# A change to a kernel

A Trainium2 kernel in raw Bass. Each change is traced through the code before it is run; then its result is given, and at the end why.

## The inputs

From the reference program:

~~~python
kernel_name = 'mk_sandwich_d1_jaxref_r4_343e3b'
_drawn_inputs = setup_inputs
def setup_inputs(seed: int=0):
    np.random.seed(seed)
    _w = jnp.asarray
    def _L0_attn_setup():
        import jax, jax.numpy as jnp
        import numpy as np
        H = 16
        G = 4
        THETA = 10000.0
        def _rope(x, cos, sin):
            x0 = x[..., ::2]
            x1 = x[..., 1::2]
            r0 = x0 * cos - x1 * sin
            r1 = x0 * sin + x1 * cos
            return jnp.stack([r0, r1], axis=-1).reshape(x.shape)
        key = jax.random.key(seed)
        ks = jax.random.split(key, 5)
        B, S, D = (2, 512, 256)
        return {'x': jax.random.normal(ks[0], (B, S, D), jnp.float32), 'Wq': jax.random.normal(ks[1], (D, D), jnp.float32) * 0.02, 'Wk': jax.random.normal(ks[2], (D, D // G), jnp.float32) * 0.02, 'Wv': jax.random.normal(ks[3], (D, D // G), jnp.float32) * 0.02, 'Wo': jax.random.normal(ks[4], (D, D), jnp.float32) * 0.02}
    _L0_attn_in = _L0_attn_setup()
    def _L0_ffn_setup():
        import jax, jax.numpy as jnp
        import numpy as np
        THRESH_FACTOR = 0.7
        def ternary_quantize(w):
            delta = THRESH_FACTOR * jnp.mean(jnp.abs(w))
            return jnp.where(w > delta, 1.0, jnp.where(w < -delta, -1.0, 0.0)).astype(w.dtype)
        key = jax.random.key(seed)
        k1, k2, k3 = jax.random.split(key, 3)
        B, S, D_IN, D_OUT = (8, 1024, 256, 256)
        inp = {'input': jax.random.normal(k1, (B, S, D_IN), dtype=jnp.float32), 'weight': jax.random.normal(k2, (D_OUT, D_IN), dtype=jnp.float32) * (1.0 / np.sqrt(D_IN)), 'alpha': jnp.ones((1,), dtype=jnp.float32), 'bias': jax.random.normal(k3, (D_OUT,), dtype=jnp.float32) * (1.0 / np.sqrt(D_IN))}
        return inp
    _L0_ffn_in = _L0_ffn_setup()
    _d = {'L0_attn_x': _L0_attn_in['x'], 'L0_attn_Wq': _L0_attn_in['Wq'], 'L0_attn_Wk': _L0_attn_in['Wk'], 'L0_attn_Wv': _L0_attn_in['Wv'], 'L0_attn_Wo': _L0_attn_in['Wo'], 'L0_ffn_weight': _L0_ffn_in['weight'], 'L0_ffn_alpha': _L0_ffn_in['alpha'], 'L0_ffn_bias': _L0_ffn_in['bias']}
    _x0 = _d['L0_attn_x']
    _d['L0_attn_x'] = jax.random.normal(jax.random.fold_in(jax.random.key(seed), 1), (8, 1024, 256), dtype=_x0.dtype)
    del _x0
    return _d
def setup_inputs(seed=0):
    import zlib
    import numpy as np
    out = dict(_drawn_inputs(seed))
    spreads = {}
    factors = {'L0_attn_Wq': 3.738, 'L0_attn_Wk': 3.697, 'L0_ffn_bias': 8.0}
    for name, (base, spread) in spreads.items():
        noise = np.random.default_rng([zlib.crc32(name.encode()), seed]).standard_normal(out[name].shape)
        drawn = base * np.exp(spread * noise) if base else spread * noise
        out[name] = jnp.asarray(drawn.astype(out[name].dtype))
    for name, factor in factors.items():
        out[name] = (out[name] * factor).astype(out[name].dtype)
    return out
~~~

## The kernel

This version passes the check below. Parts that the changes do not touch are left out, as marked.

~~~python
import concourse.bass as bass
from concourse import mybir
from contextlib import ExitStack
F32 = mybir.dt.float32
F16 = mybir.dt.float16
I32 = mybir.dt.int32
ALU = mybir.AluOpType
ACT = mybir.ActivationFunctionType
AX = mybir.AxisListType
P = 128
B, S, D = 8, 1024, 256
H, HKV = 16, 4
G = H // HKV
HD = D // H
NPAIR = HD // 2
HALF = S // 2
KT = S // P
ST = HALF // P
# ... lines 19 to 34 left out
KVP = G // 2
# ... lines 36 to 38 left out
LAG = 2
# ... lines 40 to 44 left out
FOLD = 2 * G * HALF // P
# ... lines 46 to 93 left out
class Half:
    def __init__(self, b, qc, scores=True, maxima=STEPS, turned=range(1, HKV + 1), pro=None, pro1=None,
                 epi=None, late=None, rot=None, base=0, first=0, steps=STEPS, load_x=None, mom=None, normed=None, flush=True):
# ... lines 97 to 103 left out
        self.base = base
# ... lines 105 to 123 left out
        self.last = self.alone and epi is not None
# ... lines 125 to 162 left out
    def ring_free(self, n):
        return self.base + n - RING + 1
    def done(self, *job):
        return self.base + self.place[job] + 1
def sandwich_kernel(nc, x, wq, wk, wv, wo, wf, alpha, bias, rope_q, rope_k, out):
    ctx = ExitStack()
    with ctx:
        def sb(name, shape, dt):
            return ctx.enter_context(nc.sbuf_tensor(name, shape, dt))
        def sem(name):
            return ctx.enter_context(nc.semaphore(name))
# ... lines 174 to 179 left out
        probs = sb("probs", [P, PSLOTS, G, HALF], F32)
# ... lines 181 to 183 left out
        row_max = sb("row_max", [P, 2, G * ST], F32)
        max_parts = sb("max_parts", [P, 2, 2, MROWS, KVP * ST], F16)
        max_rows = sb("max_rows", [MROWS * G * ST, 2, P], F16)
# ... lines 187 to 192 left out
        cs_q = sb("cs_q", [P, 2, S], F32)
        cs_k = sb("cs_k", [P, 2, HALF], F32)
        heads = sb("heads", [P, 2, HALF], F32)
        pairs = sb("pairs", [P, DT, HALF], F32)
        sums = sb("sums", [P, DT, FOLD], F32)
        inv_sums = sb("inv_sums", [P, DT, FOLD], F32)
        inv_rows = sb("inv_rows", [P, DT, HALF], F32)
        inv_dram = nc.dram_tensor("inv_sums_dram", (DT, 2 * G, HALF), F32, kind="Internal").ap()
        attnT = sb("attnT", [P, DT, HALF], F32)
        actT = sb("actT", [P, DT, HALF], F32)
        act_parts = sb("act_parts", [P, 2, DT, HALF], F16)
        act = sb("act", [P, ST, D], F32)
        res = sb("res", [P, ST, D], F32)
        wq_in = sb("wq_in", [P, DT, D], F32)
        wk_in = sb("wk_in", [P, DT, HKV * HD], F32)
        wv_sb = sb("wv_sb", [P, DT, HKV * HD], F32)
        wq_sb = sb("wq_sb", [P, DT, 2, NPAIR, 2, NPH], F32)
        wk_sb = sb("wk_sb", [P, DT, 2, NPAIR, HKV], F32)
        wq_parts = sb("wq_parts", [P, 2, DT, 2, P], F16)
        wk_parts = sb("wk_parts", [P, 2, DT, 2, NPAIR * HKV], F16)
        wo_sb = sb("wo_sb", [P, DT, D], F32)
        wo_parts = sb("wo_parts", [P, 2, DT, D], F16)
        attn_parts = sb("attn_parts", [P, 2, DT, HALF], F16)
        wf_in = sb("wf_in", [P, DT, D], F32)
        wf_tern = sb("wf_tern", [P, DT, D], F32)
        wf_neg = sb("wf_neg", [P, DT, D], F32)
        wfT = sb("wfT", [P, DT, D], F16)
        bias_sb = sb("bias_sb", [P, D], F32)
        alpha_sb = sb("alpha_sb", [P, 1], F32)
        alpha_unit = sb("alpha_unit", [P, 1], F32)
        abs_sum = sb("abs_sum", [P, 1], F32)
        delta = sb("delta", [P, 2], F32)
        ones = sb("ones", [P, P], F32)
        ident = sb("ident", [P, P], F32)
        ident_h = sb("ident_h", [P, P], F16)
        norms = sb("norms", [P, 2], F32)
        units = sb("scale_units", [P, 2], F32)
        scales = sb("scales", [P, 2], F32)
        exp_unit = sb("exp_unit", [P, 1], F32)
        out_norms = sb("out_norms", [P, 2], F32)
        out_units = sb("out_units", [P, 2], F32)
        out_scales = sb("out_scales", [P, 2], F32)
        out_unscale = sb("out_unscale", [P, 1], F32)
        m_half = sb("m_half", [P, KT], F32)
        def stats(name, n):
            return (sb(f"{name}_bn", [P, n, 6], F32), sb(f"{name}_mv", [P, n, 2], F32),
                    sb(f"{name}_nm", [P, n], F32), sb(f"{name}_ve", [P, n], F32),
                    sb(f"{name}_rs", [P, n], F32), sem(f"{name}_joined"))
        st_x, st_a, st_y, st_f = stats("sx", KT), stats("sa", ST), stats("sy", ST), stats("sf", ST)
        ring = ctx.enter_context(nc.psum_tensor("ring", [P, RING, 512], F32))
        smax = ctx.enter_context(nc.psum_tensor("smax", [P, 2, 2, 512], F32))
        pv = ctx.enter_context(nc.psum_tensor("pv", [P, 512], F32))
        fold_out = smax[:, 0, 1, 0:2 * P]
        picked = smax[P // 2:P, 1, 0, :]
        inv_out = smax[:, 1, 1, :]
        pick_rows = wq_in[:, 0, :].rearrange("p (c j d) -> p c j d", c=ST, j=G)
        inv_fold = wq_in[:, 1, :]
        pick_q = probs[:, 2, 0, :].bitcast(F16).rearrange("p (s e b m) -> p s e b m", s=KVP, e=2, b=2)
        pick_k = probs[:, 2, 1, 0:HALF // 2].bitcast(F16).rearrange("p (a b m) -> p a b m", a=2, b=2)
        w_loaded = sem("w_loaded")
        proj_loaded = sem("proj_loaded")
        late_loaded = sem("late_loaded")
        consts = sem("consts")
        w_cols = sem("w_cols")
        w_high = sem("w_high")
        w_parted = sem("w_parted")
        x_high = sem("x_high")
        x_parted = sem("x_parted")
        w_prep = sem("w_prep")
        squared = sem("squared")
        summed = sem("summed")
        normed = sem("normed")
        rooted = sem("rooted")
        scaled = sem("scaled")
        abs_done = sem("abs_done")
        alpha_scaled = sem("alpha_scaled")
        x_loaded = sem("x_loaded")
        x_first = [sem(f"x_first{n}") for n in range(KT // XT_TILES)]
        res_loaded = sem("res_loaded")
        ring_full = sem("ring_full")
        ring_read = sem("ring_read")
        max_full = sem("max_full")
        max_read = sem("max_read")
        max_split = sem("max_split")
        max_loaded = sem("max_loaded")
        pv_step = sem("pv_step")
        heads_read = sem("heads_read")
        heads_moved = sem("heads_moved")
        inverted = sem("inverted")
        inv_stored = sem("inv_stored")
        inv_spread = sem("inv_spread")
        sums_folded = sem("sums_folded")
        sums_inverted = sem("sums_inverted")
        last_picked = sem("last_picked")
        last_paired = sem("last_paired")
        pick_made = sem("pick_made")
        inverses_out = sem("inverses_out")
        tile_scaled = sem("tile_scaled")
        v_ready = sem("v_ready")
        x_mom = sem("x_mom")
        a_mom = sem("a_mom")
        y_mom = sem("y_mom")
        f_mom = sem("f_mom")
        x_norm = sem("x_norm")
        a_norm = sem("a_norm")
        y_added = sem("y_added")
        y_norm = sem("y_norm")
        f_norm = sem("f_norm")
        act_part = sem("act_part")
# ... lines 302 to 328 left out
        def schedule(half, eng, prepare=None):
# ... lines 330 to 334 left out
            h = Half(0, 0, scores=False, turned=(0,), base=at, first=-LEAD, steps=0,
# ... lines 336 to 338 left out
            h = Half(0, 0, pro=1, mom=1, normed=1, load_x=2, base=at, flush=False)
            half(h)
            at += h.count
            for b in range(B - 2):
                h = Half(b, 1, pro1=b + 1, epi=(b, 0), late=(b - 1, 1) if b > 0 else None, rot=(b + 1, 0),
                         base=at, normed=b + 2)
                half(h)
                at += h.count
                h = Half(b + 1, 0, pro=b + 2, epi=(b, 1), late=(b, 0), rot=(b + 1, 1),
                         base=at, load_x=b + 3 if b + 3 < B else None,
# ... lines 349 to 351 left out
            h = Half(B - 2, 1, pro1=LAST, epi=(B - 2, 0), late=(B - 3, 1), rot=(LAST, 0), base=at)
            half(h)
            at += h.count
            h = Half(LAST, 0, epi=(B - 2, 1), late=(B - 2, 0), rot=(LAST, 1), base=at)
            half(h)
            at += h.count
            h = Half(LAST, 1, epi=(LAST, 0), late=(B - 2, 1), maxima=STEPS - LEAD, turned=range(1, HKV), base=at)
            half(h)
            at += h.count
            h = Half(B, 0, scores=False, maxima=0, turned=(), epi=(LAST, 1), late=(LAST, 0), base=at)
# ... lines 362 to 367 left out
        def join(eng, st, n, mom, nth):
# ... lines 369 to 375 left out
            eng.tensor_scalar(nm[:, :], mv[:, :, 0], -0.5, None, ALU.mult).then_inc(joined, 1)
            eng.tensor_scalar(ve[:, :], ve[:, :], 1.0 / D, EPS, ALU.mult, ALU.add).then_inc(joined, 1)
            eng.tensor_scalar(mv[:, :, 1], mv[:, :, 1], 0.5, None, ALU.mult).then_inc(joined, 1)
            eng.wait_ge(joined, at + 6)
            eng.tensor_tensor(mv[:, :, 1], mv[:, :, 1], mv[:, :, 1], ALU.mult).then_inc(joined, 1)
# ... lines 381 to 383 left out
        def normalise(eng, dst, src, st, tiles, norm, nth, per):
            _, _, nm, _, rs, _ = st
            eng.wait_ge(norm, RAISED + nth * per + 1)
            for t in tiles:
                eng.tensor_scalar(dst[:, t, :], src[:, t, :], nm[:, t:t + 1], rs[:, t:t + 1],
                                  ALU.add, ALU.mult).then_inc(norm, 1)
        def rotate_first_k(eng, mul, out):
            own, other = rot_in[:, 0, 0, :], rot_in[:, 0, 1, :]
            eng.wait_ge(k_swapped, 4 * 16)
            eng.tensor_tensor(mul[:, 0, :], own, cs_k[:, 0, :], ALU.mult).then_inc(rot_step, 1)
            eng.tensor_tensor(mul[:, 1, :], other, cs_k[:, 1, :], ALU.mult).then_inc(rot_step, 1)
            eng.wait_ge(rot_step, 2)
            eng.tensor_tensor(out, mul[:, 0, :], mul[:, 1, :], ALU.add).then_inc(rot_step, 1)
        def rotate_first_q(eng, h, r, op, done):
# ... lines 398 to 400 left out
            eng.wait_ge(ring_read, h.done("Q", 0, 1, 1))
            eng.tensor_tensor(rot_mul[:, 2 * r, :], even, cs[:, r, :], ALU.mult).then_inc(done, 1)
            eng.tensor_tensor(rot_mul[:, 2 * r + 1, :], odd, cs[:, 1 - r, :], ALU.mult).then_inc(done, 1)
            eng.wait_ge(done, 2)
            eng.tensor_tensor(rot_out[:, r, :], rot_mul[:, 2 * r, :], rot_mul[:, 2 * r + 1, :], op).then_inc(done, 1)
        def rotate_k(eng, h):
# ... lines 407 to 409 left out
            eng.tensor_tensor(rot_mul[:, 0, :], own, cs_k[:, 0, :], ALU.mult).then_inc(rot_step, 1)
            eng.tensor_tensor(rot_mul[:, 1, :], other, cs_k[:, 1, :], ALU.mult).then_inc(rot_step, 1)
# ... lines 412 to 415 left out
        def rotate_q(eng, h, row, a):
# ... lines 417 to 419 left out
            eng.wait_ge(ring_read, h.base)
            at_least(eng, rot_step, before)
            eng.tensor_tensor(rot_mul[:, 0, :], even, cs[:, 0, :], ALU.mult).then_inc(rot_step, 1)
            eng.tensor_tensor(rot_mul[:, 1, :], odd, cs[:, 1, :], ALU.mult).then_inc(rot_step, 1)
            eng.tensor_tensor(rot_mul[:, 2, :], even, cs[:, 1, :], ALU.mult).then_inc(rot_step, 1)
            eng.tensor_tensor(rot_mul[:, 3, :], odd, cs[:, 0, :], ALU.mult).then_inc(rot_step, 1)
# ... lines 426 to 447 left out
        def split_x(eng, h, n):
# ... lines 449 to 452 left out
            eng.wait_ge(ring_read, h.done("XT", dt, c))
            eng.wait_ge(ring_full, h.base)
# ... lines 455 to 473 left out
        def split_act(eng, h, nth, dt):
            eng.wait_ge(ring_read, h.done("HT", dt))
# ... lines 476 to 479 left out
        def add_bias(eng, h, tiles):
            for t in tiles:
                eng.wait_ge(ring_read, h.done("FF", t, 1) if h.alone else h.done("FF", t // 2 * 2, 2))
# ... lines 483 to 492 left out
        def scale_heads(eng, h, pair):
            eng.wait_ge(inv_spread, (h.pair0 + pair + 1) * 16)
            if pair < 0:
                eng.wait_ge(ring_full, h.base)
            elif h.epi is not None:
                eng.wait_ge(ring_full, h.done("WO", ST - 1, 1))
            eng.tensor_tensor(attnT[:, pair % DT, :], pairs[:, pair % DT, :], inv_rows[:, pair % DT, :], ALU.mult)\
# ... lines 500 to 521 left out
        def between(eng, h, s):
            if s in SCALED and (h.scores if SCALED[s] >= 0 else h.flush and not h.last):
# ... lines 524 to 555 left out
        def _(eng):
# ... lines 557 to 597 left out
            def swap_k(h):
                eng.wait_ge(ring_read, h.done("K"))
# ... lines 600 to 629 left out
            def spread_inverses(h, pair):
                at_least(eng, divided, h.pair0 + pair)
                eng.wait_ge(inv_stored, (h.pair0 + pair + 1) * 16)
                eng.dma_start(inv_rows[:, pair % DT, :],
                              inv_dram[pair % DT, :, :].unsqueeze(1).broadcast_to([2 * G, HD, HALF]))\
                   .then_inc(inv_spread, 16)
            def half(h):
                if h.load_x is not None and h.pro is None:
                    eng.wait_ge(ring_full, h.base)
                    load_x(h.load_x)
                if h.scores or h.flush:
                    eng.wait_ge(ring_full, h.base)
                if h.scores and h.qc == 0 and h.flush:
                    take_k(h.b, HKV - 1)
                for s in h.steps:
                    if s % KT == LAG and ((s > LAG and h.scores) or (s == LAG and h.flush and not h.last)):
# ... lines 646 to 656 left out
                    if s in INVERT and (h.scores if INVERT[s] >= 0 else h.flush and not h.last):
# ... lines 658 to 664 left out
                    if h.turns(s):
                        nxt = h.qc * HKV + s // KT + 1
                        qc, g = nxt // HKV % 2, nxt % HKV
                        eng.wait_ge(ring_read, h.done("MT", s // KT))
# ... lines 669 to 672 left out
                    if s in SPREAD and (h.scores if SPREAD[s] >= 0 else h.flush and not h.last):
                        spread_inverses(h, SPREAD[s])
                    if h.scores and h.qc == 1 and s % KT == 0 and s > 0 and h.b is not LAST:
                        eng.wait_ge(ring_full, h.done("ST", s - 1, G - 1))
# ... lines 677 to 693 left out
                elif h.pro1 is not None and not h.scores:
# ... lines 695 to 698 left out
        def _(eng):
# ... lines 700 to 704 left out
            for m in (ident, ident_h):
                eng.affine_select(out=m[:, :], in_=m[:, :], compare_op=ALU.not_equal, fill=1.0, base=0,
# ... lines 707 to 712 left out
            def make_picks():
# ... lines 714 to 728 left out
                eng.tensor_copy(pick_rows, ident[:, :].rearrange("p (c j r) -> p c j r", c=ST, j=G)[:, :, :, 0:1]
                                .broadcast_to([P, ST, G, HD])).then_inc(pick_made, 1)
            def square_out():
                eng.wait_ge(late_loaded, 4 * 16)
                eng.wait_ge(proj_loaded, 3 * 16)
                eng.tensor_tensor(attnT[:, :, 0:D], wo_sb[:, :, :], wo_sb[:, :, :], ALU.mult).then_inc(out_squared, 1)
                eng.tensor_tensor(actT[:, :, 0:HKV * HD], wv_sb[:, :, :], wv_sb[:, :, :], ALU.mult).then_inc(out_squared, 1)
# ... lines 736 to 744 left out
            def root_out():
# ... lines 746 to 750 left out
                eng.tensor_scalar(out_units[:, :], out_units[:, :], ENTRY_MOST, None, ALU.mult).then_inc(out_rooted, 1)
            def part_out():
                eng.tensor_scalar(wo_sb[:, :, :], wo_sb[:, :, :], out_scales[:, 0:1], None, ALU.mult).then_inc(wo_scaled, 1)
# ... lines 754 to 758 left out
            def take_v(h, b, g):
                eng.tensor_scalar(v_cols[:, g, :, :].rearrange("p k (c v) -> p k c v", v=2)[:, :, :, 0],
                                  v_next[:, :, g * HD:(g + 1) * HD], out_scales[:, 1:2], None, ALU.mult).then_inc(v_ready, 1)
            def half(h):
                for s in h.steps:
# ... lines 764 to 769 left out
                    if h.lead and s == PART_OUT:
                        eng.wait_ge(out_scaled, 1)
                        eng.wait_ge(ring_read, h.base)
# ... lines 773 to 778 left out
                    if h.scores and h.qc == 1 and s in V_TAKEN and h.b is not LAST:
                        eng.wait_ge(ring_read, h.done("VN"))
# ... lines 781 to 793 left out
        def _(eng):
# ... lines 795 to 802 left out
            def key_rows():
                eng.wait_ge(consts, CONSTS)
                for a in range(2):
                    eng.wait_ge(rows_full, a + 1)
                    for at in (0, SIDE):
                        eng.activation(k_rows[at:at + KROWS, 0, a * HALF:(a + 1) * HALF],
                                       smax[at:at + KROWS, 1, a, :], ACT.Copy).then_inc(k_loaded[0], 8)
            def query_rows():
                for slot in range(KVP):
                    eng.wait_ge(rows_full, 2 + slot + 1)
                    eng.activation(q_rows[0:SIDE + KROWS, 0, slot, :], smax[0:SIDE + KROWS, 0, slot, :], ACT.Copy)\
                       .then_inc(q_made, 1)
            def move(dst, src, unit=1.0):
                eng.activation(dst, src, ACT.Copy, scale=unit).then_inc(ring_read, 1)
            def columns(part):
                return (part[0] * HALF // 2, (part[0] + 1) * HALF // 2) if part else (0, HALF)
            def half(h):
                n = 0
                for s in h.steps:
# ... lines 822 to 827 left out
                    if h.last and s == LAG:
# ... lines 829 to 833 left out
                    for i, j in enumerate(JORDER):
                        if i == 2 and (s + LEAD) % KT == 0 and h.first < s <= h.maxima:
                            high_max(h, (s + LEAD) // KT - 1)
                        if h.scores:
                            eng.wait_ge(ring_full, h.done("ST", s, j))
                            eng.activation(probs[:, s % PSLOTS, j, :], ring[:, (h.base + n) % RING, :], ACT.Exp,
                                           scale=score_unit).then_inc(ring_read, 1)
                            n += 1
                        n = copy_jobs(h, h.jobs_behind(s, i), n)
            def high_max(h, g):
                nth, par = h.group0 + g, g % 2
                eng.wait_ge(max_read, (nth + 1) * G * ST)
                if h.scores:
                    eng.wait_ge(ring_full, h.done("MT", g - 3) if g >= 3 else h.base)
                rows = row_max[:, par, :].rearrange("p (r n) -> p r n", r=2)
                eng.activation(max_parts[:, par, :, 0, :], rows, ACT.Copy, scale=1.0 / ROW_UNIT).then_inc(max_split, 1)
            def copy_jobs(h, jobs, n):
                for job in jobs:
                    kind, a = job[0], job[1:]
                    src = ring[:, (h.base + n) % RING, :]
                    eng.wait_ge(ring_full, h.done(*job))
                    if kind == "MT":
                        par = (a[0] + 1) % 2
                        at_least(eng, max_loaded, (h.group0 + a[0]) * 32)
                        move(max_rows[:, par, :], src[0:MROWS * G * ST, 0:P // 2].bitcast(F16))
                    elif kind == "XT":
                        at_least(eng, x_parted, (h.pro - 1) * len(XT_JOBS))
                        move(xT[:, a[0], a[1] * HALF:(a[1] + 1) * HALF], src, X_UNIT)
                    elif kind == "K":
# ... lines 863 to 866 left out
                    elif kind == "Q":
# ... lines 868 to 871 left out
                    elif kind == "VT":
                        move(vT[:, :], src, 1.0 / X_UNIT)
                    elif kind == "VN":
# ... lines 875 to 877 left out
                    elif kind == "V":
# ... lines 879 to 881 left out
                    elif kind == "WT":
                        move(wfT[:, :, :].rearrange("p t n -> p (t n)"), src)
                    elif kind == "HT":
                        eng.activation(actT[:, a[0], :], src, ACT.Copy, scale=ACT_UNIT).then_inc(ring_read, 1)
                    elif kind == "WO":
# ... lines 887 to 889 left out
                    elif kind == "FF":
                        eng.activation(act[:, a[0]:a[0] + a[1], :].rearrange("p t n -> p (t n)"), src[:, 0:a[1] * D],
                                       ACT.Copy, scale=alpha_unit[:, 0:1])\
                           .then_inc(ring_read, 1)
# ... lines 894 to 896 left out
                nth = h.group0 + g
                eng.wait_ge(pv_step, (nth + 1) * KT)
                at_least(eng, heads_moved, (nth - 1) * 32)
                eng.activation(heads[:, g % 2, :], pv[:, :], ACT.Copy).then_inc(heads_read, 1)
            schedule(half, eng, prepare)
        @block.tensor
        def _(eng):
            eng.wait_ge(consts, CONSTS_FIRST)
            def warm(n):
                for _ in range(n):
                    eng.matmul(smax[:, 0, 0, 0:P], ident[:, :], ident[:, :], start=True, stop=True)
            warm(WARM)
            eng.wait_ge(squared, 2)
            for dt in range(DT):
                eng.matmul(smax[:, 1, 0, 0:D], ones[:, :], wf_tern[:, dt, :], start=(dt == 0), stop=(dt == DT - 1))
            for dt in range(DT):
                mm = eng.matmul(smax[:, 1, 1, 0:HKV * HD], ones[:, :], wf_neg[:, dt, 0:HKV * HD],
                                start=(dt == 0), stop=(dt == DT - 1))
            mm.then_inc(summed, 1)
            warm(WARM_BEHIND)
            eng.wait_ge(consts, CONSTS)
            def prepare(at):
                eng.wait_ge(ring_read, at)
            def maxima(h, g, part, side, c):
                nth = h.group0 + g
                at = h.qc * HKV + g
                qc, kv, row = at // HKV % 2, at % HKV, h.b + at // NGROUP
                if part == 0 and side == 1 and c == 0:
                    if h.scores or kv > 0:
                        eng.wait_ge(q_loaded[qc], (row + 1) * 16 * 2)
                    else:
                        eng.wait_ge(q_made, 1)
                    eng.wait_ge(k_loaded[kv], (row + 1) * 16 * 2)
                if part == 0 and side == 0 and c == 0 and not h.scores and kv == 0:
                    eng.wait_ge(q_made, 2)
                unit = 2 * part + 1 - side
                if c == 0:
                    at_least(eng, max_read, nth * G * ST + unit - 1)
                jp, qt = part // ST, part % ST
                at, to = side * SIDE, side * SIDE + KROWS
                mm = eng.matmul(smax[:, side, c, :],
                                q_rows[at:to, qc, kv * KVP + jp, qt * P:(qt + 1) * P],
                                k_rows[at:to, kv, c * 512:(c + 1) * 512], start=True, stop=True)
                if c == 1:
                    mm.then_inc(max_full, 1)
            def values(h, s, first, last):
                step = h.group0 * KT + s
                g, kt = s // KT % HKV, s % KT
                if first == 0:
                    if kt == 0:
                        at_least(eng, heads_read, h.group0 + s // KT)
                        if h.qc == 0:
# ... lines 949 to 954 stand in the diff
                for j in range(G):
                    mm = eng.matmul(pv[j * VCOLS:(j + 1) * VCOLS, cols], v_cols[:, g, kt, :],
                                    probs[:, s % PSLOTS, j, cols], start=(kt == 0 and first == 0),
                                    stop=(kt == KT - 1), skip_group_check=True)
                if last == 2:
                    mm.then_inc(pv_step, 1)
            def half(h):
                n = 0
                for s in h.steps:
                    g, kt = s // KT, s % KT
                    mg, mkt = (s + LEAD) // KT, (s + LEAD) % KT
                    parts = h.values_at(s) if (h.scores and s >= LAG) or (h.flush and s < LAG) else {}
                    if h.alone and h.pro is not None and s == KEY_ROWS:
                        key_rows()
                    if h.alone and h.pro is not None and s == QUERY_ROWS:
                        query_rows()
                    if h.last and s == 0:
# ... lines 972 to 983 stand in the diff
                        if s < h.maxima:
                            maxima(h, mg, mkt, 1 - i // 2, i % 2)
                        if h.lead and i % 2 == 1 and s < 2 - LEAD:
                            sum_out((s + LEAD) * 2 + i // 2)
                        if h.scores:
                            if i == 0 and kt == 0:
                                eng.wait_ge(max_loaded, (h.group0 + g + 1) * 32)
                            at_least(eng, ring_read, h.ring_free(n))
                            at, to = j % 2 * SIDE, j % 2 * SIDE + SROWS
                            eng.matmul(ring[:, (h.base + n) % RING, :],
                                       k_rows[at:to, g, kt * P:(kt + 1) * P],
                                       q_rows[at:to, h.qc, g * KVP + j // 2, :], start=True, stop=True)\
                               .then_inc(ring_full, 1)
                            n += 1
                        if i == 1:
                            n = projections(h, h.jobs_behind(s, i), n)
                        if i in parts:
                            values(h, s - LAG, *parts[i])
                        if i != 1:
                            n = projections(h, h.jobs_behind(s, i), n)
            def key_rows():
                eng.wait_ge(picks_made, 2 + 4 * NBLK)
                eng.wait_ge(parts_step, split_at(0, "K") + 2)
                for a in range(2):
                    for part in range(2):
                        mm = eng.matmul(smax[0:SIDE + KROWS, 1, a, :], pick_k[:, a, part, 0:SIDE + KROWS],
                                        k_parts[:, part, :], start=(part == 0), stop=(part == 1))
                    mm.then_inc(rows_full, 1)
            def query_rows():
                eng.wait_ge(parts_step, split_at(0, "Q0") + 2)
                for slot in range(KVP):
                    for part in range(2):
                        for e in range(2):
                            mm = eng.matmul(smax[0:SIDE + KROWS, 0, slot, :], pick_q[:, slot, e, part, 0:SIDE + KROWS],
                                            q_parts[:, part, e, 0, :], start=(part + e == 0), stop=(part + e == 2))
                    mm.then_inc(rows_full, 1)
            def sum_out(n):
                eng.wait_ge(out_squared, 2)
                dt = n % DT
                if n < DT:
                    mm = eng.matmul(pv[:, 0:D], ones[:, :], attnT[:, dt, 0:D], start=(dt == 0), stop=(dt == DT - 1))
                else:
                    mm = eng.matmul(pv[:, D:D + HKV * HD], ones[:, :], actT[:, dt, 0:HKV * HD],
                                    start=(dt == 0), stop=(dt == DT - 1))
                if n == 2 * DT - 1:
                    mm.then_inc(out_summed, 1)
            def fold_sums(h, which):
                eng.wait_ge(heads_read, h.group0 - 1 + which)
                for c in range(ST):
# ... lines 1033 to 1042 stand in the diff
            def projections(h, jobs, n):
                for job in jobs:
                    kind, a = job[0], job[1:]
                    dst = ring[:, (h.base + n) % RING, :]
                    at_least(eng, ring_read, h.ring_free(n))
                    if kind == "MT":
                        nth = h.group0 + a[0] + 1
                        par = (a[0] + 1) % 2
                        eng.wait_ge(max_split, (nth + 1) * 2)
                        mm = eng.transpose(dst[0:MROWS * G * ST, 0:P // 2].bitcast(F16),
                                           max_parts[:, par, :, :, :].rearrange("p r m n -> p (r m n)"),
                                           ident_h[:, :])
                    elif kind == "XT":
                        eng.wait_ge(x_norm, RAISED + h.pro * (KT + 1) + 1 + (a[1] + 1) * ST)
                        for t in range(ST):
                            mm = eng.transpose(dst[:, t * P:(t + 1) * P],
                                               x_in[:, a[1] * ST + t, a[0] * P:(a[0] + 1) * P],
                                               ident[:, :])
                    elif kind == "K":
                        if h.alone:
                            eng.wait_ge(w_cols, 2 * DT)
                        if h.alone and a[0] == 0:
                            eng.wait_ge(abs_done, 1)
                            eng.matmul(smax[:, 0, 1, 0:1], ones[:, :], abs_sum[:, :], start=True, stop=True).then_inc(w_prep, 1)
                        if h.alone:
                            eng.wait_ge(ring_read, h.done("XT", 1, 1))
                            products = [(wk_sb[:, dt, :, :, :].rearrange("p e i h -> p e (i h)"), xT[:, dt, :])
                                        for dt in range(DT)]
                        else:
                            eng.wait_ge(w_parted, 2)
                            eng.wait_ge(x_parted, h.pro * len(XT_JOBS))
                            products = [(wk_parts[:, wm, dt, :, :], x_parts[:, xm, dt, :])
                                        for xm, wm in PRODUCTS for dt in range(DT)]
                        first, last = (a[0] * HALF // 2, (a[0] + 1) * HALF // 2) if a else (0, HALF)
                        for k, (w, xs) in enumerate(products):
                            for half_of, eo in ((0, 0), (0, 1), (1, 0), (1, 1)):
                                tile = (half_of * 2 + eo) * NPAIR * HKV
                                mm = eng.matmul(dst[tile:tile + NPAIR * HKV, 0:last - first], w[:, eo, :],
                                                xs[:, half_of * HALF + first:half_of * HALF + last],
                                                start=(k == 0), stop=(k == len(products) - 1),
                                                skip_group_check=True)
                    elif kind == "Q" and h.alone:
                        eng.wait_ge(w_cols, 6 * DT)
                        first, last = (a[2] * HALF // 2, (a[2] + 1) * HALF // 2) if a[2:] else (0, HALF)
                        at = a[0] * HALF
                        for dt in range(DT):
                            mm = eng.matmul(dst[:, 0:last - first],
                                            wq_sb[:, dt, a[1], :, :, :].rearrange("p i r h -> p (i r h)"),
                                            xT[:, dt, at + first:at + last], start=(dt == 0), stop=(dt == DT - 1))
                    elif kind == "Q":
                        eng.wait_ge(w_parted, 2)
                        eng.wait_ge(x_parted, (h.pro1 if a[0] else h.pro) * len(XT_JOBS))
                        at = a[0] * HALF
# ... lines 1096 to 1099 left out
                    elif kind == "WT":
# ... lines 1101 to 1105 left out
                    elif kind == "VT":
# ... lines 1107 to 1111 left out
                    elif kind == "VN":
                        eng.wait_ge(ring_read, h.done("VT"))
                        for t in range(ST):
                            mm = eng.transpose(dst[:, t * P:(t + 1) * P], vT[:, t * P:(t + 1) * P], ident[:, :])
                    elif kind == "V":
# ... lines 1117 to 1124 left out
                    elif kind == "HT":
# ... lines 1126 to 1129 left out
                    elif kind == "WO":
                        if h.alone:
                            eng.wait_ge(divided, (h.epi[0] * 2 + h.epi[1] + 1) * 2 - 1)
                            eng.wait_ge(tile_scaled, a[0] + 1)
# ... lines 1134 to 1142 left out
                    elif kind == "FF":
# ... lines 1144 to 1155 left out
        def _(eng):
            def part_columns():
                for dt in range(DT):
                    for eo in range(2):
                        eng.tensor_scalar(wk_sb[:, dt, eo, :, :],
                                          wk_in[:, dt, :].rearrange("p (h i e) -> p e i h", h=HKV, e=2)[:, eo],
                                          scales[:, 1:2], W_UNIT, ALU.mult, ALU.mult).then_inc(w_cols, 1)
                for dt in range(DT):
                    for eo in range(2):
                        for side in range(2):
                            eng.tensor_scalar(wq_sb[:, dt, eo, :, side, :],
                                              wq_in[:, dt, :].rearrange("p (h r i e) -> p r e i h", h=NPH, r=2, e=2)[:, side, eo],
                                              scales[:, 0:1], W_UNIT, ALU.mult, ALU.mult).then_inc(w_cols, 1)
            def square_weights():
                eng.wait_ge(w_loaded, 2 * 16)
                eng.tensor_tensor(wf_tern[:, :, :], wq_in[:, :, :], wq_in[:, :, :], ALU.mult).then_inc(squared, 1)
                eng.tensor_tensor(wf_neg[:, :, 0:HKV * HD], wk_in[:, :, :], wk_in[:, :, :], ALU.mult)\
                   .then_inc(squared, 1)
            def measure_weights():
                eng.wait_ge(summed, 1)
                eng.tensor_reduce(norms[:, 0:1], smax[:, 1, 0, 0:D], AX.X, ALU.max).then_inc(normed, 1)
                eng.tensor_reduce(norms[:, 1:2], smax[:, 1, 1, 0:HKV * HD], AX.X, ALU.max).then_inc(normed, 1)
                eng.wait_ge(normed, 2)
                eng.tensor_scalar(norms[:, :], norms[:, :], NORM_LEAST, None, ALU.max).then_inc(normed, 2)
            def scale_weights():
                eng.wait_ge(rooted, 1)
                eng.tensor_scalar(units[:, :], units[:, :], ENTRY_MOST, None, ALU.mult).then_inc(scaled, 1)
# ... lines 1183 to 1187 left out
            def scale_scores():
                eng.tensor_tensor(exp_unit[:, :], scales[:, 0:1], scales[:, 1:2], ALU.mult).then_inc(scaled, 1)
# ... lines 1190 to 1192 left out
                eng.tensor_scalar(exp_unit[:, :], exp_unit[:, :], 1.25, None, ALU.mult).then_inc(scaled, 1)
# ... lines 1194 to 1197 left out
                eng.tensor_scalar(exp_unit[:, :], exp_unit[:, :], SCALE, None, ALU.mult).then_inc(scaled, 1)
            def swap_first_k(h):
                eng.wait_ge(ring_read, h.done("K", 1))
# ... lines 1201 to 1208 left out
            def scale_out():
# ... lines 1210 to 1213 left out
                eng.tensor_tensor(out_unscale[:, :], out_scales[:, 0:1], out_scales[:, 1:2], ALU.mult).then_inc(out_scaled, 1)
                eng.wait_ge(out_scaled, 2)
                eng.reciprocal(out_unscale[:, :], out_unscale[:, :]).then_inc(out_scaled, 1)
            def prepare_forward():
                eng.wait_ge(late_loaded, 4 * 16)
                eng.tensor_scalar(alpha_unit[:, :], alpha_sb[:, :], 1.0 / ACT_UNIT, None, ALU.mult)\
                   .then_inc(alpha_scaled, 1)
                eng.wait_ge(w_prep, 1)
                eng.tensor_scalar(delta[:, 0:1], smax[:, 0, 1, 0:1], 1.0 / (D * D), THRESH, ALU.mult, ALU.mult)\
                   .then_inc(w_prep, 1)
                eng.wait_ge(w_prep, 2)
                eng.tensor_scalar(delta[:, 1:2], delta[:, 0:1], -1.0, None, ALU.mult).then_inc(w_prep, 1)
            def join_here(st, n, mom, nth):
# ... lines 1227 to 1232 left out
                eng.tensor_scalar(nm[:, :], mv[:, :, 0], -1.0, None, ALU.mult).then_inc(mom, 1)
                eng.tensor_scalar(ve[:, :], mv[:, :, 1], EPS, None, ALU.add).then_inc(mom, 1)
            def due(s, when, first, last):
                at = when.index(s) if s in when else 0
                return range(at + min(first, when.count(s)), at + min(last, when.count(s)))
            def statistics(h, s, first, last):
                for mom, when in h.moments:
                    for t in due(s, when, first, last):
                        if mom == 0:
                            eng.wait_ge(x_first[t // XT_TILES], 16)
                        elif t == 0:
# ... lines 1244 to 1249 left out
                for t in due(s - h.behind, A_MOM, first, last):
                    if t == 0:
                        eng.wait_ge(a_norm, RAISED + nth * (ST + 1))
                    eng.wait_ge(ring_read, h.done("WO", t, 1))
# ... lines 1254 to 1256 left out
                for t in due(s - h.behind, Y_MOM, first, last):
                    if t == 0:
                        eng.wait_ge(y_norm, RAISED + nth * (ST + 1))
                    eng.wait_ge(y_added, nth * ST + t + 1)
                    eng.bn_stats(st_y[0][:, t, :], res[:, t, :]).then_inc(y_mom, 1)
                    if h.alone and t == ST - 1:
                        join_here(st_y, ST, y_mom, nth)
                for t in due(s - h.behind, F_MOM, first, last):
                    if t == 0:
                        eng.wait_ge(f_norm, RAISED + nth * (ST + 2))
                    eng.wait_ge(biased, nth * ST + t + 1)
                    eng.bn_stats(st_f[0][:, t, :], act[:, t, :]).then_inc(f_mom, 1)
                    if h.alone and t == ST - 1:
                        join_here(st_f, ST, f_mom, nth)
            def reduce_max(h, g, unit):
                eng.wait_ge(max_full, (h.group0 + g) * G * ST + unit + 1)
                side, at = 1 - unit % 2, (1 - unit % 2) * KVP * ST + unit // 2
                eng.tensor_reduce(row_max[:, g % 2, at:at + 1],
                                  smax[:, side, :, :].rearrange("p c n -> p (c n)"),
                                  AX.X, ALU.max).then_inc(max_read, 1)
            def invert(h, pair):
                eng.wait_ge(heads_moved, (h.pair0 + pair + 1) * 2 * 32)
                eng.reciprocal(inv_sums[:, pair % DT, :], sums[:, pair % DT, :]).then_inc(inverted, 1)
            def split_max(h, g):
                nth, par = h.group0 + g, g % 2
                eng.wait_ge(max_split, nth * 2 + 1)
                rows = row_max[:, par, :].rearrange("p (r n) -> p r n", r=2)
                eng.scalar_tensor_tensor(max_parts[:, par, :, 1, :], rows, 1.0 / ROW_UNIT, max_parts[:, par, :, 0, :],
                                         ALU.mult, ALU.subtract).then_inc(max_split, 1)
            def half(h):
                for s in h.steps:
                    g, part = (s + LEAD) // KT, (s + LEAD) % KT
                    room = h.between_units(s)
                    if s < h.maxima:
                        if part == 0:
                            at_least(eng, max_split, (h.group0 + g - 1) * 2)
                        reduce_max(h, g, 2 * part)
                        statistics(h, s, 0, room)
                        reduce_max(h, g, 2 * part + 1)
                        if part == 0 and s > h.first:
                            split_max(h, g - 1)
                        if h.lead and s == NORM_OUT:
                            norm_out()
                        if h.lead and s == SCALE_OUT:
                            scale_out()
                    else:
                        statistics(h, s, 0, room)
                        if s == h.maxima and s > h.first:
                            split_max(h, g - 1)
                    if h.last and s in (0, LAG):
                        which = s // LAG
                        eng.wait_ge(sums_folded, 1 + which)
                        eng.reciprocal(inv_fold[:, which * P:(which + 1) * P], fold_out[:, which * P:(which + 1) * P])\
                           .then_inc(sums_inverted, 1)
                    if h.last and s == LAG:
# ... lines 1312 to 1319 stand in the diff
                        invert(h, INVERT[s])
                    if h.alone and h.epi is not None:
                        between(eng, h, s)
                    statistics(h, s, room, KT)
                    if h.alone and h.pro is not None:
                        if s == h.x_norm - 1:
                            square_weights()
                        if s == h.x_norm:
                            measure_weights()
                            between(eng, h, s)
                            scale_weights()
                            prepare_forward()
                        if s == Q_ROT_FIRST:
                            swap_first_k(h)
                            rotate_first_k(eng, probs[:, 0, :, :], probs[:, 0, 2, :])
                            split_k(eng, 0, probs[:, 0, 2, :])
                            rotate_first_q(eng, h, 0, ALU.subtract, rot_first)
                            rotate_first_q(eng, h, 1, ALU.add, rot_other)
                            eng.wait_ge(rot_first, 3)
                            eng.wait_ge(rot_other, 3)
                            eng.sem_inc(rot_step, ROT_OPS[1])
                            split_q(eng, 0, 0)
                            scale_scores()
# ... lines 1343 to 1349 stand in the diff
RAISED = 1
CONSTS = 8
CONSTS_FIRST = 6
WP_TURNED = 7
def rope_tables():
    import numpy as np
    inv = 1.0 / THETA ** (np.arange(0, D, 2, dtype=np.float32) / np.float32(D))
    ang = np.arange(S, dtype=np.float32)[None, :] * inv.astype(np.float32)[:, None]
    cs = np.stack([np.cos(ang), np.sin(ang)]).astype(np.float32)
    q = cs.reshape(2, NPH, 2, NPAIR, S).transpose(0, 3, 2, 1, 4).reshape(2, P, S)
    c, sn = (cs[i, :NPAIR].reshape(NPAIR, 2, HALF).transpose(1, 0, 2) for i in range(2))
    k = np.zeros((2, 2, NPAIR, HKV, 2, HALF), np.float32)
    k[:, :, :, :, 0] = c[:, None, :, None]
    k[:, 0, :, :, 1] = -sn[:, :, None]
    k[:, 1, :, :, 1] = sn[:, :, None]
    return np.ascontiguousarray(q), k.reshape(P, 2, HALF)
_INS = ["L0_attn_x", "L0_attn_Wq", "L0_attn_Wk", "L0_attn_Wv", "L0_attn_Wo", "L0_ffn_weight",
        "L0_ffn_alpha", "L0_ffn_bias"]
def kernel(**inputs):
    import numpy as np
    import concourse.bacc as bacc
    from concourse.bass_utils import run_bass_kernel_spmd as run
    nc = bacc.Bacc("TRN2", target_bir_lowering=False, num_devices=1)
    arrays = {f"in_{n}": np.ascontiguousarray(inputs[n]) for n in _INS}
    arrays["rope_q"], arrays["rope_k"] = rope_tables()
    args = [nc.dram_tensor(n, a.shape, F32, kind="ExternalInput").ap() for n, a in arrays.items()]
    out = nc.dram_tensor("out_0", (B, S, D), F32, kind="ExternalOutput").ap()
    sandwich_kernel(nc, *args, out)
    r = run(nc, [arrays], core_ids=[0])
    return r.results[0]["out_0"]
~~~

## The check

Each version is built for the chip and then run in the instruction-level simulator with its race detector on. The run must end, and the outputs must be finite and agree with the reference within bounds. A version can fail by a data race, a semaphore race, a deadlock, NaN or inf, wrong values, a read of memory that it has not written, or a refusal by the build. The simulator fills memory that was never written with NaN and refuses most reads of bytes that still belong to an earlier tile.

## Change 1, to the kernel above

~~~diff
--- before.py
+++ after.py
@@ -949,6 +949,8 @@
                             eng.wait_ge(v_ready, h.b * HKV + g + 1)
                     if s >= 0:
                         eng.wait_ge(ring_read, h.done("ST", s, G - 1))
+                    elif h.last:
+                        eng.wait_ge(ring_read, h.base + (s + 1) * G)
                     else:
                         eng.wait_ge(ring_read, h.base)
                 cols = slice(first * HALF // 2, last * HALF // 2)
@@ -972,12 +974,14 @@
                         eng.wait_ge(max_read, h.group0 * G * ST)
                         fold_sums(h, 0)
                         eng.wait_ge(pick_made, 1)
-                        put_inverses(0)
                     if h.last and s == LAG:
+                        eng.wait_ge(sums_inverted, 1)
+                        put_inverses(0, (0, 1))
                         fold_sums(h, 1)
                         eng.matmul(picked, ident[:, 0:P:2], heads[:, 1, :], start=True, stop=True).then_inc(last_picked, 1)
-                        warm(WARM_FOLD)
-                        put_inverses(1)
+                        put_inverses(0, (2, 3))
+                        eng.wait_ge(sums_inverted, 2)
+                        put_inverses(1, range(ST))
                     if h.last and s in WARM_AT:
                         warm(WARM_AT[s])
                     for i, j in enumerate(JORDER):
@@ -1033,10 +1037,9 @@
                     mm = eng.matmul(fold_out[c * VCOLS:(c + 1) * VCOLS, which * P:(which + 1) * P], ident[:, 1:P:G],
                                     heads[:, which, c * P:(c + 1) * P], start=True, stop=True, skip_group_check=True)
                 mm.then_inc(sums_folded, 1)
-            def put_inverses(which):
-                eng.wait_ge(sums_inverted, 1 + which)
+            def put_inverses(which, tiles):
                 at = which * P // 2
-                for t in range(ST):
+                for t in tiles:
                     eng.matmul(inv_out[at:at + P // 2, t * P:(t + 1) * P], pick_rows[:, t, :, :].rearrange("p j d -> p (j d)"),
                                inv_fold[:, which * P:(which + 1) * P], start=True, stop=True, skip_group_check=True)\
                        .then_inc(inverses_out, 1)
@@ -1312,8 +1315,8 @@
                         eng.wait_ge(heads_moved, (h.group0 - 1) * 32)
                         eng.wait_ge(last_paired, 1)
                         eng.wait_ge(ring_full, h.base)
-                        eng.wait_ge(inverses_out, 2 * ST)
                         for t in range(ST):
+                            eng.wait_ge(inverses_out, ST + t + 1)
                             eng.tensor_tensor(attnT[:, 1, t * P:(t + 1) * P], pairs[:, 1, t * P:(t + 1) * P],
                                               inv_out[:, t * P:(t + 1) * P], ALU.mult).then_inc(tile_scaled, 1)
                     if s in INVERT and (h.scores if INVERT[s] >= 0 else h.flush and not h.last):
@@ -1343,7 +1346,6 @@
             schedule(half, eng)
 WARM = 14
 WARM_BEHIND = 10
-WARM_FOLD = 8
 WARM_AT = {12: 38, 22: 16}
 NORM_LEAST = 1e-30
 ENTRY_MOST = 724.0
~~~

### Trace

1. The hunks, in order.
 - `values`: for `h.last` and s < 0 the wait on `ring_read` becomes `h.base + (s + 1) * G`. It covers `probs` slots and `pv`.
 - PE `half`: `put_inverses(0)` leaves s == 0. At s == LAG there are now a wait on `sums_inverted` 1, tiles 0,1 of pair row 0, `fold_sums(h, 1)`, `picked`, tiles 2,3, a wait for 2, then `put_inverses(1, range(ST))`. `warm(WARM_FOLD)` goes.
 - `put_inverses`: takes tiles and loses its wait.
 - Vector: `inverses_out >= 2 * ST` becomes `ST + t + 1` per tile.
 - The constant `WARM_FOLD` goes.

2. Lowered `ring_read` wait. LAG = 2, so steps 0 and 1 of the last half call `values` with s = -2 and -1. With G = 4 the waits are base-4 and base. Is exp of the previous half's step 30 complete at base-4? Step 31 of that half contains four "ST" reads, plus any copy jobs behind them. The last four increments therefore all belong to step 31 or later, so base-4 covers all of step 30. The printed `ring_read` increments come from the Scalar queue, which the Trainium skill (PSUM page) calls strict FIFO. For s = -1 the wait equals base, as before. The threshold is right.

3. Does the lowered wait expose another buffer? `values` reads `probs[:, s % PSLOTS]` and `v_cols` of g = 3, and writes `pv`. The `v_ready` and `heads_read` waits apply at kt == 0, while these calls have kt = 6 and 7, inside a group already opened. Ring writes in `projections` have their own `ring_free` wait. The first hunk is closed.

4. Counts of `sums_inverted`. Vector at s == 0 waits for `sums_folded` 1 and runs the reciprocal of columns 0:128, giving 1. At s == 2 it waits for 2 and gives 2. PE at s == 0 runs `fold_sums(h, 0)`, which gives `sums_folded` 1. At s == 2 it waits for 1, runs two inverse matmuls, then `fold_sums(h, 1)` gives 2, and the wait for 2 follows. Each wait's producer depends only on earlier PE work, so there is no cycle among these instructions.

5. Bank of `fold_out`. It is `smax[:, 0, 1, 0:256]`, one bank. Could `fold_sums(h, 1)` write columns 128:256 while Vector reads columns 0:128? The new `eng.wait_ge(sums_inverted, 1)` stands ahead of `fold_sums(h, 1)`, so the first reciprocal has finished. The second reciprocal runs after `sums_folded` 2, and PE writes only (1,0) and (1,1) meanwhile. Removing `warm` takes away only writes to bank (0,0). This suspicion is answered by that wait.

6. Sources of the inverse matmuls. `pick_rows` is `wq_in[:, 0]`; `eng.wait_ge(pick_made, 1)` remains at s == 0, ahead of all three calls. `inv_fold[:, 0:128]` is covered by `sums_inverted` 1, and columns 128:256 by 2. `inv_out` is bank (1,1); its old reader is the maxima reduction, closed by `max_read >= h.group0 * G * ST`, also still at s == 0. The operands remain SBUF for PE input and PSUM for output.

7. Count of `inverses_out`. Row 0 tiles 0,1 give 1,2; tiles 2,3 give 3,4; row 1 tiles 0 to 3 give 5,6,7,8. Vector waits 5 for t = 0, 6 for t = 1, 8 for t = 3. At 5, tile 0 has partitions 0:64 from the first increment and partitions 64:128 from the fifth. MATMULs complete in program order, so the exact bytes read at each t are written and ordered. By bytes alone there is no race.

8. Banks behind those waits. `inv_out = smax[:, 1, 1, :]` is 512 fp32, 2 KiB, exactly one bank. Can PE write it while Vector reads it? For which = 1, `at = 64`, so each matmul writes partitions 64:128, quadrants 2 and 3. Trip t = 0: Vector passes at 5 and reads columns 0:128 on partitions 0:128, quadrants 0 to 3. PE has the row 1 matmuls for tiles 1, 2 and 3 directly behind tile 0, with no wait between them inside the `for t in tiles` loop. They write columns 128:512 of the same bank and quadrants 2,3. Nothing makes tile 1's matmul wait for `tile_scaled` 1.

9. Middle and last trips. At t = 1 Vector needs 6, and PE may be writing tile 2 or 3. At t = 2 it needs 7, and PE may be writing tile 3. At t = 3 it needs 8 and all writes are finished. Thus three Vector reads have unordered PE writes in the same bank × quadrant. The old `eng.wait_ge(inverses_out, 2 * ST)` put every PE write before the first read, and that ordering has gone.

10. Do disjoint columns excuse this? The Trainium skill's page "PSUM — Partial Sum Buffer" says a TensorE write and a VectorE read in one bank and quadrant collide even at different addresses, that hardware does not arbitrate, and that guarding goes by bank × quadrant. Disjoint columns therefore do not help. Another Vector wait cannot help either: `last_paired` and `heads_moved` order other data, and `ring_full >= h.base` does not cover these later PE matmuls.

11. Remaining places. Start flags: each inverse matmul has start=True and one pass, so cleared written-bits for other columns do no harm. `picked` occupies bank (1,0), partitions 64:128, apart from `inv_out`. `WARM_FOLD` has no other printed use. The left-out lines around the reader of `picked` are not shown and are unchanged by the diff.

12. Weighing. Semaphore counts, the lowered `ring_read` wait and the values all close. What remains is the per-tile read of bank (1,1) beside the row 1 matmuls for later tiles, unordered on every schedule and likely to overlap, because those matmuls are queued back to back. The forecast is a report of a PSUM bank conflict between PE and Vector; the doubt is whether the detector judges by bank or only by bytes.

Verdict before the run: it fails with a data race (chance of passing: 20 in 100).

### Result

The version failed with a data race.

~~~text
PsumBankConflict: PSUM bank conflict (core 0): DVE READ(smax) and the earlier PE WRITE(smax) both use PSUM bank 6, partitions 64-95, and nothing orders them: the earlier instruction is PE instruction #9074 and engine DVE is only synchronized with PE instructions through #9071.
Prior Instruction I-22900 :  PE Matmult out=[dt.float32@smax_set+132992:[[2048, 64], [1, 128]]] in=[dt.float32@wq_in_set+384:[[512, 128], [1, 128]], dt.float32@wq_in_set+192:[[512, 128], [1, 64]]] start_tensor_calc=True stop_tensor_calc=True tile_size=(128, 64) tile_position=(0, 64)  update:S[inverses_out]++1
Current Instruction I-25907 : DVE TensorTensor wait:S[inverses_out]>=5 out=[dt.float32@attnT_set+512:[[1024, 128], [1, 128]]] in=[dt.float32@pairs_set+512:[[1024, 128], [1, 128]], dt.float32@smax_set+1536:[[2048, 128], [1, 128]]] op=AluOpType.mult  update:S[tile_scaled]++1
~~~

## Trying a fix

Steps 8 to 10 found it: PE #9074, writing `smax` at partition 64, column 384, is row 1's tile 3; Vector's tile 0 read waits only for `inverses_out` 5, PE #9071. The repair orders all eight bank 6 writes before the first read; this wait is the faulty line.

~~~diff
--- before.py
+++ after.py
@@ -1316,6 +1316,6 @@
                         eng.wait_ge(last_paired, 1)
                         eng.wait_ge(ring_full, h.base)
+                        eng.wait_ge(inverses_out, 2 * ST)
                         for t in range(ST):
-                            eng.wait_ge(inverses_out, ST + t + 1)
                             eng.tensor_tensor(attnT[:, 1, t * P:(t + 1) * P], pairs[:, 1, t * P:(t + 1) * P],
                                               inv_out[:, t * P:(t + 1) * P], ALU.mult).then_inc(tile_scaled, 1)
~~~

The eight increments, four per pair row, all come from PE before Vector's first read, so the bank has no later writer beside the four reads. What the producers wait for from Vector, `sums_inverted` 1 and 2 among it, is all given earlier in the Vector queue, so no cycle appears. The split `put_inverses` calls and the lowered `ring_read` wait stay. The remaining doubt is a second fault behind the lowered wait or in left-out lines; the counts make that unlikely. Chance of passing: 90 in 100.

The patched version passed the check.

The run confirms that no conflict on the bank is left once the wait stands at `2 * ST` ahead of the loop; the patched version was not run on a chip. The patch cures the fault. It gives up the reads of tiles 0 to 2 beside later row 1 writes. Waits for `tile_scaled` between PE's row 1 matmuls would also order them. No run tested the lowered `ring_read` wait or the split of row 0 alone.

## Why change 1 failed

The deciding rule is on the Trainium skill's PSUM page: accesses by two engines must be kept apart by bank × quadrant, not by address. Before the change, `eng.wait_ge(inverses_out, 2 * ST)` protected the lines: all writes of both pair rows came before Vector's first read. A chip is exposed too: that page reports `PSUM_COLLISION`, with colliding reads mostly wrong, if the accesses overlap in time (not run).

The trace in hindsight. Steps 8 to 10 decided it. The counts of step 7 and the threshold of step 2 hold. The result settles the doubt in step 12: the checker judges by bank and partitions, not only by bytes. Step 11 left the reader of `picked` to left-out lines; the patched version leaves those lines unchanged and passes.

To carry over. When one wait for a whole PSUM bank is split into waits per tile, check whether the producer's next tiles write the same bank and quadrants during the read; disjoint columns do not separate two different engines among TensorE, VectorE and ScalarE.
